# A change to a kernel

A Trainium2 kernel in Tile. Each change is traced through the code before it is run; then its result is given, and at the end why.

## The inputs

From the reference program:

~~~python
kernel_name = 'mk_gnn_resnorm_d4_gnn_r16_8f65f5'
~~~

The reference program's inputs, by name, type and shape:

~~~text
x: float32 [6250, 256]
src: int32 [106250]
dst: int32 [106250]
edge_type_16: int32 [106250]
edge_type_32: int32 [106250]
edge_weight1: float32 [106250, 1]
L0_gnn_W_l: float32 [256, 256]
L0_gnn_b_l: float32 [256]
L0_gnn_W_r: float32 [256, 256]
L0_gnn_gamma: float32 [256]
L0_gnn_beta: float32 [256]
L1_gnn_relvectors: float32 [16, 256]
L1_gnn_w_ih: float32 [768, 256]
L1_gnn_w_hh: float32 [768, 256]
L1_gnn_b_ih: float32 [768]
L1_gnn_b_hh: float32 [768]
L2_gnn_bases: float32 [8, 256, 256]
L2_gnn_w_comp: float32 [32, 8]
L3_gnn_W_qkv: float32 [256, 768]
L3_gnn_W_o: float32 [256, 256]
L3_gnn_ln1_g: float32 [256]
L3_gnn_ln1_b: float32 [256]
L3_gnn_W_i: float32 [256, 1024]
L3_gnn_W_out2: float32 [1024, 256]
L3_gnn_ln2_g: float32 [256]
L3_gnn_ln2_b: float32 [256]
~~~

## The kernel

This version passes the check below. Parts that the changes do not touch are left out, as marked.

~~~python
from contextlib import ExitStack
import numpy as np
import concourse.bass as bass
import concourse.tile as tile
from concourse import mybir
from concourse._compat import with_exitstack
F32 = mybir.dt.float32
F32R = mybir.dt.float32r
BF16 = mybir.dt.bfloat16
I32 = mybir.dt.int32
AF = mybir.ActivationFunctionType
ALU = mybir.AluOpType
# ... lines 13 to 16 left out
PSUM = bass.MemoryType.PSUM
DRAM = bass.MemoryType.DRAM
N, D, E = 6250, 256, 106250
NP = N + 128
K = 16
LB = 43
STEP = 128 * K - LB
G = -(-E // STEP)
# ... lines 25 to 29 left out
WD = WQ + LB + 128
NBAD = 10
# ... lines 32 to 34 left out
    return bass.AP(tensor=ap.tensor, offset=ap.offset, ap=[[0, p]] + [list(s) for s in ap.ap[1:]])
class _Gnn:
    def __init__(self, ctx, tc, a):
        self.ctx, self.tc, self.nc, self.a = ctx, tc, tc.nc, a
    def setup(self):
        nc, a = self.nc, self.a
        cp = self.cp = self.ctx.enter_context(self.tc.tile_pool(name="const", bufs=1))
        dp = self.ctx.enter_context(self.tc.tile_pool(name="dram", bufs=1, space=DRAM))
# ... lines 43 to 45 left out
        self.xq = dp.tile([NP, 4 * D], F32, name="xq")
        self.lanes = dp.tile([G, 4, 128], F32, name="lanes")
        self.pick = dp.tile([G * 4, 128, 2, 4, 128], BF16, name="pick")
# ... lines 49 to 57 left out
        self.slot = ep.tile([128, G, K], I32, name="slot")
# ... lines 59 to 67 left out
        self.ident = cp.tile([128, 128], F32, name="ident")
# ... lines 69 to 72 left out
        raw = cp.tile([128, G + 1], F32, name="raw")
# ... lines 74 to 80 left out
        with self.tc.tile_pool(name="setup", bufs=1) as sp:
# ... lines 82 to 86 left out
        self.w1 = xs.enter_context(self.tc.tile_pool(name="w1", bufs=1))
# ... lines 88 to 125 left out
        st = pool.tile([128, 6], F32, name="st")[0:n]
        nc.vector.bn_stats(st, y)
        mv = pool.tile([128, 2], F32, name="mv")[0:n]
# ... lines 129 to 142 left out
    def layer0(self, background):
# ... lines 144 to 146 left out
        with ExitStack() as ctx:
# ... lines 148 to 179 left out
                        S = sp.tile([128, 128], F32, name="S")
# ... lines 181 to 193 left out
                            pv = ps.tile([128, 2], F32, name="po")
                        S = sp.tile([128, 128], F32, name="S")
# ... lines 196 to 208 left out
                pt = ps.tile([128, 2, 128], F32, name="pt")
# ... lines 210 to 213 left out
                po = ps.tile([128, D], F32, name="po")
# ... lines 215 to 227 left out
                on = wk.tile([128, D], F32, name="on", bufs=2)
                nc.scalar.activation(on, ob, AF.Copy, scale=ss)
                pu = ps.tile([128, 2, 128], F32, name="pt")
# ... lines 231 to 244 left out
            with tc.tile_pool(name="ownp", bufs=1) as op:
# ... lines 246 to 255 left out
            A, B = (self.w1.tile([128, 2], F32, name=n) for n in "AB")
# ... lines 257 to 275 left out
        pt = ps.tile([128, 2, 128], F32, name="pt")[0:G, 0]
# ... lines 277 to 280 left out
    def close_up(self, pp):
# ... lines 282 to 284 left out
        with self.tc.tile_pool(name="close", bufs=1, side="right") as sp:
            for t in range(2):
                n = 4 * min(GB, G - GB * t)
                tile_ = lambda name, dt=I32, w=WD: sp.tile([4 * GB, w], dt, name=name)[0:n]
                def load(name, dt=I32, w=WD + 2):
                    v = tile_(name, dt, w)
                    nc.sync.dma_start(v, a[name][t, 0:n])
                    return v
# ... lines 293 to 306 left out
                sh, n1, m, P = tile_("sh"), tile_("n1", F32, WD + 1), tile_("m"), tile_("P")
# ... lines 308 to 325 left out
                W, A = src[:, 0:WD].bitcast(F32), sh
# ... lines 327 to 340 left out
                P = P[:, 0:WQ]
                def turned(out, v, add=None):
                    pt = pp.tile([128, 4, 128], F32, name="pt")[:, :, 0:n]
# ... lines 344 to 384 left out
        mv = pool.tile([128, 2, 2], F32, name="mvb")
# ... lines 386 to 397 left out
    def activate(self):
        nc, tc, a = self.nc, self.tc, self.a
        A, B = self.AB
# ... lines 401 to 404 left out
        with ExitStack() as ctx:
            pool = lambda n, b, **k: ctx.enter_context(tc.tile_pool(name=n, bufs=b, **k))
            wk, sm, ps = pool("l0k2", 3, reuse_waits="tile"), pool("l0m2", 6), pool("l0p2", 4, space=PSUM)
            ctx.enter_context(tc.manual_schedule(engines=ORDERED))
            xs, rT, pt, mv, hl, yn = self.residuals, {}, {}, {}, {}, {}
            def relu(q):
                rT[q] = wk.tile([128, 2, B3, 128], F32, name="rT")
                for h in range(2):
                    nc.scalar.activation(rT[q][:, h, 0:size(q)], outT[:, q * B3:q * B3 + size(q), h], AF.Relu,
                                         bias=B[:, h:h + 1], scale=A[:, h:h + 1])
# ... lines 415 to 421 left out
            def stats(q):
                mv[q] = sm.tile([128, B3, 2], F32, name="mvs")
                st = sm.tile([128, B3, 6], F32, name="st")
# ... lines 425 to 428 left out
            def root(q):
                nc.scalar.activation(mv[q][:, 0:size(q), 1], mv[q][:, 0:size(q), 1], AF.Sqrt, bias=self.eps(1e-5))
            def shift(q):
                n = size(q)
                nc.vector.reciprocal(mv[q][:, 0:n, 1], mv[q][:, 0:n, 1])
                nc.vector.scalar_tensor_tensor(mv[q][:, 0:n, 0], mv[q][:, 0:n, 0], -1.0, mv[q][:, 0:n, 1], ALU.mult, ALU.mult)
            def norm(q):
                n = size(q)
                nc.scalar.activation(yn[q][:, 0], pt[q][0][:, 0], AF.Identity,
                                     bias=mv[q][:, 0, 0:1], scale=mv[q][:, 0, 1:2])
# ... lines 439 to 443 left out
            def high(q):
                n = size(q)
                hl[q] = wk.tile([128, B3, 2, D], F32R, name="hl")
# ... lines 447 to 459 left out
    def weights1(self, ps):
        nc, tc, a = self.nc, self.tc, self.a
        wp = self.w1
# ... lines 463 to 469 left out
        with tc.tile_pool(name="l1b", bufs=1) as sp:
# ... lines 471 to 477 left out
            for c in range(3):
                pr = ps.tile([128, D], F32, name="po")[0:16]
# ... lines 480 to 488 left out
    def layer1(self):
        nc, tc, a = self.nc, self.tc, self.a
        load = self.weights2()
        with ExitStack() as ctx:
            pool = lambda n, b, **k: ctx.enter_context(tc.tile_pool(name=n, bufs=b, **k))
            wp, ps = pool("l1w", 1), pool("l1p", 1, space=PSUM)
# ... lines 495 to 501 left out
            sp, wk, sm, gp = pool("l1s", 24), pool("l1k", 2), pool("l1m", 4), pool("l1g", 20)
            ctx.enter_context(tc.manual_schedule(engines=ORDERED))
            chunks = [(g, j) for g in range(G) for j in range(OWN)]
            AHEAD = 10
            o, ready = {}, {}
            def fetch(g, j):
# ... lines 508 to 513 left out
                S = sp.tile([128, 128], F32R, name="S")
# ... lines 515 to 518 left out
            def add(g, j):
# ... lines 520 to 522 left out
                t, S, Sb = ready.pop((g, j))
# ... lines 524 to 531 left out
            def rows(g):
                nr = self.node0(g)
                hl = hls[g] = wk.tile([128, 2, D], F32, name="hl", bufs=3)
# ... lines 535 to 540 left out
            def gru(g):
# ... lines 542 to 550 left out
                pt = ps.tile([128, 4, 128], F32, name="pt")
# ... lines 552 to 589 left out
                st = sm.tile([128, 6], F32, name="st6")
                nc.vector.bn_stats(st, y)
                mv = sm.tile([128, 2], F32, name="mv")
# ... lines 593 to 602 left out
            load = load(wk)
# ... lines 604 to 620 left out
    def weights2(self):
        nc, tc, a = self.nc, self.tc, self.a
        st = self.stack2 = ExitStack()
        wp = st.enter_context(tc.tile_pool(name="w2", bufs=1, side="right"))
# ... lines 625 to 629 left out
        def load(pool):
            for b in range(8):
                self.split(pool, bases[:, :, b], a["bases"][b].rearrange("(h p) o -> p h o", p=128))
                yield
            for c in range(0, 3 * D, D):
                self.split(pool, Wqkv[:, :, :, c:c + D], a["Wqkv"].rearrange("(h p) o -> p h o", p=128)[:, :, c:c + D])
                yield
            nc.sync.dma_start(b2, _bc(a["ln2"][1:2]))
            wc = pool.tile([96, 8], F32, name="wc")
            for i in range(3):
                nc.sync.dma_start(wc[32 * i:32 * i + 32], a["wcomp"])
            for i in range(3):
                part = slice(32 * i, 32 * i + 32)
                nc.vector.tensor_copy(wc3[part], wc[part])
                for _ in range(i):
                    nc.vector.tensor_tensor(wc[part], wc[part], wc3[part], ALU.subtract)
                    nc.vector.tensor_copy(wc3[part], wc[part])
            yield
        return load
    def split(self, pool, out, src):
        nc = self.nc
        raw = pool.tile([128, 2, D], F32, name="raw", bufs=1)
        nc.sync.dma_start(raw, src)
        nc.scalar.copy(out[:, 0], raw)
        nc.vector.tensor_tensor(out[:, 1], raw, out[:, 0].bitcast(F32), ALU.subtract)
    def windows(self, pp):
# ... lines 656 to 658 left out
        with self.tc.tile_pool(name="winp", bufs=1) as sp:
# ... lines 660 to 663 left out
                pt = pp.tile([128, 4, 128], F32, name="pt").rearrange("p a b -> p (a b)")[:, 0:(g1 - g0) * K]
# ... lines 665 to 670 left out
    def slots(self, pp):
        nc = self.nc
        with self.tc.tile_pool(name="slotp", bufs=1, side="right") as sp:
# ... lines 674 to 677 left out
            ps = [pp.tile([128, 4, 128], F32, name="pt").rearrange("p a b -> p (a b)")[:, 0:n] for _ in range(2)]
# ... lines 679 to 693 left out
    def layer2(self):
        nc, tc, a = self.nc, self.tc, self.a
        load = self.weights3()
        with ExitStack() as ctx:
            pool = lambda n, b, **k: ctx.enter_context(tc.tile_pool(name=n, bufs=b, **k))
            wp, wk, sm = pool("l2w", 1), pool("l2k", 2), pool("l2m", 4)
            gp = pool("l2g", 13)
# ... lines 701 to 713 left out
            def at(step, rank, f, *args):
                plan.setdefault(step, []).append((rank, f, args))
            class Group:
# ... lines 717 to 816 left out
                def combine(o, q):
                    if q == 0:
                        o.po = ps.tile([128, D], F32, name="po")
# ... lines 820 to 822 left out
                def stats(o, i):
                    if i == 0:
                        o.y = wk.tile([128, D], F32, name="y")
                        nc.vector.scalar_tensor_tensor(o.y, o.po, 0.0, o.x, ALU.max, ALU.add)
                        o.st = sm.tile([128, 6], F32, name="st")
                        nc.vector.bn_stats(o.st, o.y)
                    elif i == 1:
                        o.mv = sm.tile([128, 2], F32, name="mv")
# ... lines 831 to 833 left out
                def norm(o):
# ... lines 835 to 837 left out
                    o.xq = wk.tile([128, 4, D], F32, name="xq")
                    nc.scalar.activation(o.xq[:, 0], o.y, AF.Identity, bias=mv[:, 0:1], scale=mv[:, 1:2])
                def turn(o):
                    o.pt = ps.tile([128, 2, 128], F32, name="pt")
# ... lines 842 to 854 left out
                def query(o, i):
                    if i == 0:
                        o.pq = ps.tile([128, D], F32, name="pt")
# ... lines 858 to 866 left out
                def store_xq(o):
                    nc.vector.tensor_tensor(o.qh[:, 1], o.pq, o.xq[:, 2], ALU.subtract)
                    nc.sync.dma_start(self_.xq[bass.ds(o.row, 128), :], o.xq.rearrange("p h d -> p (h d)"))
            self_ = self
            terms = [(h, b, i, j) for i, js in ((0, (0, 1)), (1, (0,))) for h in range(2) for b in range(8) for j in js]
            small = [(h, i, j) for i, j in ((0, 0), (0, 1), (1, 0)) for h in range(2)]
            groups = [Group(g) for g in range(G)]
            for i in range(8):
                at(OWN * (4 + i) + 11, 9, next, load, None)
# ... lines 876 to 878 left out
    def sort(self):
        nc, tc, a = self.nc, self.tc, self.a
        W = NSORT // 128
        with ExitStack() as ctx:
            pp = ctx.enter_context(tc.tile_pool(name="sortp", bufs=2, space=PSUM))
# ... lines 884 to 888 left out
            sp = ctx.enter_context(tc.tile_pool(name="sort", bufs=1, side="right"))
# ... lines 890 to 895 left out
            pi = sp.tile([128, 1], I32, name="pi")
            nc.gpsimd.iota(pi, pattern=[[0, 1]], base=0, channel_multiplier=1)
            bit = sp.tile([128, 7], I32, name="bit")
            for m in range(7):
                nc.vector.tensor_scalar(bit[:, m:m + 1], pi, m, 1, ALU.logical_shift_right, ALU.bitwise_and)
# ... lines 901 to 916 left out
            def transpose():
                for q in range(W // 512):
                    pt = pp.tile([128, 4, 128], F32, name="pt")
                    for i in range(4):
                        nc.tensor.transpose(pt[:, i], buf[cur][:, (4 * q + i) * 128:(4 * q + i + 1) * 128], self.ident)
                    nc.scalar.copy(buf[1 - cur][:, q * 512:(q + 1) * 512], pt.rearrange("p a b -> p (a b)"))
            for k in range(1, 18):
# ... lines 924 to 926 left out
                elif k < 10:
# ... lines 928 to 930 left out
                elif k == 10:
# ... lines 932 to 962 left out
    def by_source(self, buf, pp):
# ... lines 964 to 971 left out
        at = lambda off, ap: bass.AP(tensor=keys.tensor, offset=keys.offset + off, ap=ap)
        with tc.tile_pool(name="bysrc", bufs=1) as sp:
# ... lines 974 to 976 left out
            nk = sp.tile([128, G], I32, name="nk")
            nc.sync.dma_start(nk, at(LB, [[0, 128], [STEP, G]]))
# ... lines 979 to 986 left out
            nc.vector.tensor_scalar(nk, nk, 13, 0x1FFF, ALU.logical_shift_right, ALU.bitwise_and)
            n3 = self.n3 = cp.tile([128, G + 1], F32, name="n3")
            nc.vector.tensor_copy(n3[:, 0:G], nk)
# ... lines 990 to 993 left out
            nc.vector.tensor_tensor(rel, ef, n3[:, 0:G, None].to_broadcast([128, G, K]), ALU.subtract)
# ... lines 995 to 1004 left out
            for i, j in ((0, 0), (1, K - 1)):
                col = sp.tile([128, G], F32, name=f"col{i}")
                nc.vector.tensor_copy(col, rel[:, :, j])
                pt = pp.tile([128, 4, 128], F32, name="pt")[0:G, 0]
                nc.tensor.transpose(pt, col, self.ident)
                nc.scalar.copy(ft[:, i], pt)
# ... lines 1011 to 1027 left out
    def pickers(self, g, ps, wk):
        nc = self.nc
        sts = []
        for q in range(6):
            for i in range(4):
                c = 4 * q + i
                if c < K:
                    if i == 0:
                        sts.append(wk.tile([128, 2, 4, 128], BF16, name="st", bufs=6))
# ... lines 1037 to 1040 left out
            if q > 1:
                st, n4 = sts[q - 2], min(4, K - 4 * (q - 2))
                pS = ps.tile([128, 4, 128], BF16, name="pS")
                for i in range(n4):
                    nc.tensor.transpose(pS[:, i], st[:, 0, i], self.identb)
                nc.scalar.copy(st[:, 1, 0:n4], pS[:, 0:n4])
                nc.sync.dma_start(self.pick[g * 4 + q - 2][:, :, 0:n4], st[:, :, 0:n4])
            yield
    def weights3(self):
        nc, tc, a = self.nc, self.tc, self.a
        self.stack3 = ExitStack()
        wp = self.stack3.enter_context(tc.tile_pool(name="l3w", bufs=1))
        def load():
            Wo = wp.tile([128, 2, D], F32, name="Wo")
            nc.sync.dma_start(Wo, a["Wo"].rearrange("(h p) o -> p h o", p=128))
            ln1 = wp.tile([128, 2, 2], F32, name="ln1")
            nc.sync.dma_start(ln1, a["ln1"])
# ... lines 1058 to 1067 stand in the diff
                yield
            steps, carry = [], []
            for i in range(2):
                steps.append(wp.tile([128, 8 * K + 1], F32, name=f"steps{i}"))
# ... lines 1072 to 1091 stand in the diff
            ctx.enter_context(tc.manual_schedule(engines=ORDERED | {mybir.EngineType.Pool}))
            plan = {}
            def at(step, rank, f, *args):
# ... lines 1095 to 1101 stand in the diff
                        at(s + j * 4 // 5 + 33, 3, o.add, j)
                    for q in range(NQ):
# ... lines 1104 to 1110 stand in the diff
                        at(s + p, 2, o.query, p)
                        at(s + p + 2, 3, o.multiply, p)
                    at(s + 14, 6, o.limits)
                    at(s + 19, 1, o.scan)
                    at(s + 21, 1, o.up)
                    at(s + 23, 1, o.across)
                    at(s + 25, 6, o.back)
# ... lines 1118 to 1122 left out
                    at(s + 52, 4, o.project)
                    left = G - 1 - g
                    e = s + K * left
                    last = lambda n, *v: e + v[left] if left < len(v) else s + n
                    at(last(54, 53), 0, o.residual)
                    st = last(56, 53)
                    for i in range(2):
# ... lines 1130 to 1159 stand in the diff
                        o.row = nc.values_load(self_.n3i[0:1, g:g + 1], engines=SP, min_val=0, max_val=N,
                                               skip_runtime_bounds_check_because=CHECKED)
                        Q = wk.tile([128, 2, D], F32, name="Q", bufs=2)
                        nc.sync.dma_start(Q.rearrange("p h d -> p (h d)"), self_.xq[bass.ds(o.row, 128), 2 * D:])
                        o.Q = Q.bitcast(F32R)
                        o.s = wk.tile([128, 8, K], F32, name="s", bufs=3)
                    if j % 4 == 0:
# ... lines 1167 to 1176 stand in the diff
                    for j in range(p, min(p + 2, K)):
                        for h in range(2):
                            nc.tensor.matmul(pq[:, j - p], o.ST[j // 4][:, j % 4], o.Q[:, h], start=h == 0, stop=h == 1)
                def multiply(o, p):
                    q, n = p // 4, min(2, K - p)
                    if p % 4 == 0:
                        o.pr[q] = wk.tile([128, 4, D], F32, name="pr")
                    i = p % 4
                    nc.vector.tensor_tensor(o.pr[q][:, i:i + n], o.pq.pop(p)[:, 0:n], o.t[q][:, i:i + n, 0], ALU.mult)
                def reduce(o, q):
                    n = size(q)
# ... lines 1188 to 1194 stand in the diff
                                   self_.step[:, o.g, None, :].to_broadcast([128, 8, K]))
                def scan(o):
                    st, s = steps[o.g % 2], o.s
                    m1 = wk.tile([128, 8, K], F32, name="m1", bufs=1)
                    nc.vector.tensor_tensor_scan(flat(m1), st[:, 0:8 * K], flat(s), -BIG, ALU.add, ALU.max)
                    m = o.m = wk.tile([128, 8, K], F32, name="m")
                    nc.vector.tensor_tensor_scan(flat(m)[:, ::-1], st[:, 1:][:, ::-1], flat(m1)[:, ::-1], -BIG, ALU.add, ALU.max)
                def up(o):
                    pl = o.pl = ps.tile([128, 512], F32, name="pl")
                    nc.tensor.transpose(pl[0:8, 0:128], o.m[:, :, K - 1], self_.ident)
                    nc.tensor.transpose(pl[0:8, 128:256], o.m[:, :, 0], self_.ident)
                def across(o):
                    up = o.pl[0:8, 0:256].rearrange("p (i n) -> p i n", i=2)
                    ca, ln = carry[o.g % 2], o.ln
                    nc.vector.tensor_tensor(ca[:, 0, 1:128], up[:, 0, 0:127], ln[:, 0, 1:128], ALU.add)
                    nc.vector.tensor_tensor(ca[:, 1, 0:127], up[:, 1, 1:128], ln[:, 1, 0:127], ALU.add)
                    co = o.co = wk.tile([8, 2, 128], F32, name="co", bufs=1)
                    nc.vector.tensor_tensor_scan(co[:, 0], ln[:, 2], ca[:, 0], -BIG, ALU.add, ALU.max)
                    nc.vector.tensor_tensor_scan(co[:, 1][:, ::-1], ln[:, 3][:, ::-1], ca[:, 1][:, ::-1], -BIG, ALU.add, ALU.max)
                def back(o):
                    for i in range(2):
                        nc.tensor.transpose(o.pl[:, 256 + 8 * i:264 + 8 * i], o.co[:, i], self_.ident[0:8, 0:8])
                def weigh(o):
# ... lines 1218 to 1223 left out
                        nc.vector.tensor_tensor(m, m, mm[:, i], ALU.max)
                    nc.vector.tensor_tensor(s, s, m, ALU.subtract)
                def exp(o):
                    nc.scalar.activation(o.s, o.s, AF.Exp, scale=1.0 / 32.0 ** 0.5)
                    o.weights(0)
                def weights(o, q):
                    n = size(q)
# ... lines 1231 to 1240 stand in the diff
                    if q:
                        o.weights(q)
                    vw = o.vw[q]
                    w = o.s[:, :, 4 * q:4 * q + n].rearrange("p h j -> p j h")
                    e = nc.gpsimd if q == NQ - 1 else nc.vector
                    e.tensor_tensor(vw[:, 0:n, 0:D].rearrange("p j (h d) -> p j h d", h=8),
                                            o.t[q][:, 0:n, 1].rearrange("p j (h d) -> p j h d", h=8),
                                            w[:, :, :, None].to_broadcast([128, n, 8, 32]), ALU.mult)
                def add(o, j):
                    if j == 0:
                        o.pa = ps.tile([128, D + 8], F32, name="pa")
                    nc.tensor.matmul(o.pa, o.S[j // 4][:, j % 4], o.vw[j // 4][:, j % 4], start=j == 0, stop=j == K - 1)
                def divide(o, i):
                    if i == 0:
                        o.x = nk.tile([128, D], F32, name="x")
                        nc.sync.dma_start(o.x, self_.xq[bass.ds(o.row, 128), 0:D])
                        o.dn = sm.tile([128, 8], F32, name="dn")
                        nc.vector.tensor_scalar(o.dn, o.pa[:, D:], 1e-30, None, ALU.max)
                    elif i == 1:
                        nc.vector.reciprocal(o.dn, o.dn)
                    else:
                        o.att = nk.tile([128, D], F32, name="att")
                        nc.vector.tensor_tensor(heads(o.att), heads(o.pa[:, 0:D]), o.dn[:, :, None].to_broadcast([128, 8, 32]), ALU.mult)
                def turn_att(o):
                    pt = ps.tile([128, 2, 128], F32, name="pt")
                    for h in range(2):
                        nc.tensor.transpose(pt[:, h], o.att[:, h * 128:(h + 1) * 128], self_.ident)
                    o.T = nk.tile([128, 2, 128], F32, name="T")
                    nc.scalar.copy(o.T, pt)
                def project(o):
                    o.po = ps.tile([128, D], F32, name="pt")
                    for h in range(2):
                        nc.tensor.matmul(o.po, o.T[:, h], Wo[:, h], start=h == 0, stop=h == 1)
                def residual(o):
                    o.y = nk.tile([128, D], F32, name="y")
                    nc.vector.tensor_tensor(o.y, o.po, o.x, ALU.add)
                def stats(o, i):
                    if i == 0:
                        o.six = sm.tile([128, 6], F32, name="st6")
                        nc.vector.bn_stats(o.six, o.y)
                    else:
                        o.mv = sm.tile([128, 2], F32, name="mv", bufs=8)
                        nc.vector.bn_aggr(o.mv, o.six)
# ... lines 1284 to 1322 stand in the diff
                        nc.vector.scalar_tensor_tensor(v, v, mv[:, 0:1], g2, ALU.subtract, ALU.mult)
                    elif i == 1:
                        nc.vector.reciprocal(mv[:, 1:2], mv[:, 1:2])
                    else:
                        nc.vector.scalar_tensor_tensor(v, v, mv[:, 1:2], o.x, ALU.mult, ALU.add)
                def shift(o, i):
                    if i == 0:
                        return nc.vector.reciprocal(o.mv[:, 1:2], o.mv[:, 1:2])
                    nc.vector.scalar_tensor_tensor(o.mv[:, 0:1], o.mv[:, 0:1], -1.0, o.mv[:, 1:2], ALU.mult, ALU.mult)
# ... lines 1332 to 1337 stand in the diff
                for _, f, args in sorted(plan[step], key=lambda e: e[0]):
                    f(*args)
    def note(self, col, v, op=ALU.max):
        self.nc.vector.tensor_reduce(self.bad[0:v.shape[0], col:col + 1], v, AX.XY if len(v.shape) == 3 else AX.X, ALU.max)
    def check_destinations(self):
        nc, tc = self.nc, self.tc
        W = NSORT // 128
        with tc.tile_pool(name="chk", bufs=1) as sp:
# ... lines 1346 to 1351 left out
            nc.vector.tensor_tensor(t, d[:, 1:], d[:, 0:W], ALU.subtract)
# ... lines 1353 to 1367 left out
    def check_sources(self):
        nc, tc = self.nc, self.tc
        with tc.tile_pool(name="chk3", bufs=1) as sp:
            c = sp.tile([128, G], F32, name="c")
            nc.vector.tensor_tensor(c, self.n3[:, 1:], self.n3[:, 0:G], ALU.subtract)
# ... lines 1373 to 1377 left out
    def verdict(self):
        nc, tc = self.nc, self.tc
        with tc.tile_pool(name="ver", bufs=1) as sp, tc.tile_pool(name="verp", bufs=1, space=PSUM) as pp:
# ... lines 1381 to 1385 left out
            pr = pp.tile([1, NBAD], F32, name="pr")
            nc.tensor.transpose(pr, col, self.ident[0:NBAD, 0:NBAD])
            one = sp.tile([1, 1], F32, name="one")
            nc.vector.tensor_reduce(one, pr, AX.X, ALU.add)
# ... lines 1390 to 1392 left out
    def general(self):
# ... lines 1394 to 1399 left out
        with ExitStack() as ctx:
            pool = lambda n, b, **k: ctx.enter_context(tc.tile_pool(name=n, bufs=b, **k))
            wp, wk, ps = pool("gw", 1), pool("gk", 1), pool("gp", 1, space=PSUM)
# ... lines 1403 to 1408 left out
            idb = wp.tile([128, 128], F32, name="low")
            nc.vector.tensor_tensor(idb, self.iof, self.iop, ALU.is_lt)
            def load(name, src, shape, **k):
                t = wp.tile(shape, F32, name=name)
                nc.sync.dma_start(t, src)
                return t
            def fill(acc, v):
                w = acc.shape[1]
                z = wp.tile([128, w], F32, name=f"fill{w}")
                nc.vector.memset(z, v)
                with tc.For_i(0, TR, 128) as i:
                    nc.sync.dma_start(acc[bass.ds(i, 128), :], z)
            def chunk(i, key):
                e = wk.tile([128, 4], I32, name="e")
                nc.sync.dma_start(e, a["edges"][bass.ds(i, 128), :])
# ... lines 1424 to 1427 left out
                pt = ps.tile([128, 128], F32, name="pt")
                nc.tensor.transpose(pt, kb, self.ident)
                M = wk.tile([128, 128], F32, name="M")
# ... lines 1431 to 1435 left out
                nc.vector.tensor_tensor(r[:, 1:2], r[:, 1:2], kf, ALU.subtract)
                nc.vector.tensor_tensor(r[:, 1:2], r[:, 1:2], r[:, 0:1], ALU.mult)
                nc.vector.tensor_tensor(r[:, 1:2], r[:, 1:2], kf, ALU.add)
                row = wk.tile([128, 1], I32, name="row")
                nc.vector.tensor_copy(row, r[:, 1:2])
                return e, M, row
# ... lines 1442 to 1445 left out
            def combine(acc, row, M, v, op=ALU.add):
                w = v.shape[1]
                t = fetch(f"r{w}", acc, row, w)
# ... lines 1449 to 1455 left out
                put(acc, row, t)
            def put(acc, row, t):
                nc.gpsimd.indirect_dma_start(out=acc, out_offset=bass.IndirectOffsetOnAxis(ap=row, axis=0),
# ... lines 1459 to 1463 left out
            def rows(name, table, i, n, w):
                t = wk.tile([128, w], F32, name=name)
                nc.sync.dma_start(t[0:n], table[bass.ds(i, n), :])
                return t
            def turned(name, v, n):
                w = v.shape[1] // 128
                t = wk.tile([128, w, 128], F32, name=name)
                for h in range(w):
                    pt = ps.tile([128, 128], F32, name="pt")
                    nc.tensor.transpose(pt[:, 0:n], v[0:n, h * 128:(h + 1) * 128], self.ident[0:n, 0:n])
                    nc.vector.tensor_copy(t[:, h, 0:n], pt[:, 0:n])
                return t
            def product(out, terms, n):
                for i, (l, r) in enumerate(terms):
                    nc.tensor.matmul(out[0:n], l[:, 0:n], r, start=i == 0, stop=i == len(terms) - 1)
            def norm(y, n, eps):
                mv = self.norm_stats(wk, y[0:n], eps)
                nc.vector.tensor_scalar(y[0:n], y[0:n], mv[:, 0:1], mv[:, 1:2], ALU.subtract, ALU.mult)
# ... lines 1482 to 1484 left out
            with tc.For_i(0, EC, 128) as i:
                e, M, row = chunk(i, 1)
# ... lines 1487 to 1489 left out
                combine(accs[D + 1], row, M, v)
            Wl, Wr = load("gWl", w2(a["WlT"]), [128, 2, D]), load("gWr", w2(a["WrT"]), [128, 2, D])
            bl = load("gbl", _bc(a["bl"]), [128, D])
            gam, bet = load("ggam", _bc(a["bn"][0:1]), [128, D]), load("gbet", _bc(a["bn"][1:2]), [128, D])
            tot = wp.tile([128, 2, D], F32, name="gtot")
            nc.vector.memset(tot, 0.0)
            def sage(i, n):
# ... lines 1497 to 1500 left out
                nc.vector.reciprocal(d[0:n], d[0:n])
                nc.vector.tensor_scalar(g[0:n, 0:D], g[0:n, 0:D], d[0:n], None, ALU.mult)
                gT, xT = turned("gT", g[:, 0:D], n), turned("xT", x, n)
                po = ps.tile([128, D], F32, name="po")
                product(po, list(zip(two(gT), two(Wl))) + list(zip(two(xT), two(Wr))), n)
                o = wk.tile([128, D], F32, name="o")
                nc.vector.tensor_tensor(o[0:n], po[0:n], bl[0:n], ALU.add)
# ... lines 1508 to 1512 left out
                nc.vector.reciprocal(d[0:n], d[0:n])
                nc.vector.tensor_scalar(o[0:n], o[0:n], d[0:n], None, ALU.mult)
                nc.vector.tensor_tensor(tot[0:n, 0], tot[0:n, 0], o[0:n], ALU.add)
                nc.sync.dma_start(mid[bass.ds(i, n), :], o[0:n])
            blocks(sage)
            onem = wp.tile([128, 128], F32, name="onem")
            nc.vector.memset(onem, 1.0)
            mean = wp.tile([128, 2, D], F32, name="gmean")
            def total(j):
                po = ps.tile([128, D], F32, name="po")
                nc.tensor.matmul(po, onem, tot[:, j], start=True, stop=True)
                nc.vector.tensor_scalar(mean[:, j], po, 1.0 / N, None, ALU.mult)
            total(0)
            def spread(i, n):
                o = rows("o", mid, i, n, D)
                nc.vector.tensor_tensor(o[0:n], o[0:n], mean[0:n, 0], ALU.subtract)
# ... lines 1529 to 1547 left out
            with tc.For_i(0, EC, 128) as i:
                e, M, row = chunk(i, 1)
# ... lines 1550 to 1555 left out
            def gru(i, n):
# ... lines 1557 to 1561 left out
                for out, l, W, b in ((gi, rT, Wih, bih), (gh, hT, Whh, bhh)):
                    for c in range(3):
                        po = ps.tile([128, D], F32, name="po")
# ... lines 1565 to 1582 left out
            with tc.For_i(0, EC, 128) as i:
                e, M, row = chunk(i, 1)
# ... lines 1585 to 1594 left out
            def rgcn(i, n):
# ... lines 1596 to 1598 left out
                po = ps.tile([128, D], F32, name="po")
# ... lines 1600 to 1607 left out
                    pc = ps.tile([128, D], F32, name="po")
# ... lines 1609 to 1614 left out
            with tc.For_i(0, EC, 128) as i:
                e, M, row = chunk(i, 0)
# ... lines 1617 to 1628 left out
                    pt = ps.tile([128, 128], F32, name="pt")
# ... lines 1630 to 1635 left out
            with tc.For_i(0, EC, 128) as i:
                e, M, row = chunk(i, 0)
# ... lines 1638 to 1645 left out
            Wo, Wi = load("gWo", w2(a["Wo"]), [128, 2, D]), load("gWi", w2(a["Wi"]), [128, 2, 1024])
            Wu = load("gWu", w2(a["Wu"]), [128, 8, D])
            lns = [load(f"gln{i}", _bc(r), [128, D]) for i, r in enumerate(
                (a["lnr"][0:1], a["lnr"][1:2], a["ln2"][0:1], a["ln2"][1:2]))]
            def last(i, n):
                g = rows("g264", accs[D + 8], i, n, D + 8)
                x = rows("x", xs[2], i, n, D)
                d = wk.tile([128, 8], F32, name="s8")
                nc.vector.tensor_scalar(d[0:n], g[0:n, D:], 1e-30, None, ALU.max)
                nc.vector.reciprocal(d[0:n], d[0:n])
                o = wk.tile([128, D], F32, name="o")
                nc.vector.tensor_tensor(heads(o)[0:n], heads(g[:, 0:D])[0:n], d[0:n, :, None].to_broadcast([n, 8, 32]), ALU.mult)
                oT = turned("gT", o, n)
                po = ps.tile([128, D], F32, name="po")
                product(po, list(zip(two(oT), two(Wo))), n)
                p = wk.tile([128, D], F32, name="sq")
                nc.vector.tensor_tensor(p[0:n], po[0:n], x[0:n], ALU.add)
                norm(p, n, 1e-12)
                nc.vector.tensor_tensor(p[0:n], p[0:n], lns[0][0:n], ALU.mult)
                nc.vector.tensor_tensor(p[0:n], p[0:n], lns[1][0:n], ALU.add)
                pT = turned("xT", p, n)
                u = wk.tile([128, 1024], F32, name="u1024")
                for c in range(4):
                    pi = ps.tile([128, D], F32, name="po")
                    product(pi, [(pT[:, k], Wi[:, k, c * D:(c + 1) * D]) for k in range(2)], n)
                    nc.scalar.activation(u[0:n, c * D:(c + 1) * D], pi[0:n], AF.Gelu)
                uT = turned("zT", u, n)
                po = ps.tile([128, D], F32, name="po")
                product(po, list(zip(two(uT), two(Wu))), n)
                y = wk.tile([128, D], F32, name="y")
                nc.vector.tensor_tensor(y[0:n], po[0:n], p[0:n], ALU.add)
                norm(y, n, 1e-12)
                nc.vector.tensor_tensor(y[0:n], y[0:n], lns[2][0:n], ALU.mult)
                nc.vector.tensor_tensor(y[0:n], y[0:n], lns[3][0:n], ALU.add)
                nc.vector.tensor_tensor(y[0:n], y[0:n], x[0:n], ALU.add)
                norm(y, n, 1e-5)
                nc.sync.dma_start(a["out"][bass.ds(i, n), :], y[0:n])
# ... lines 1683 to 1740 left out
def _layout(x, src, dst, edge_type_16, edge_type_32, edge_weight1, **w):
    src, dst = np.asarray(src), np.asarray(dst)
    pick = STEP * np.arange(G)[:, None] + np.arange(128 * K)[None]
# ... lines 1744 to 1750 left out
        at = STEP * np.arange(2 * GB)[:, None] + (0 if same else WQ) * np.arange(4)[None]
# ... lines 1752 to 1806 left out
~~~

## The check

Each version is built for the chip and then run in the instruction-level simulator with its race detector on. The run must end, and the outputs must be finite and agree with the reference within bounds. A version can fail by a data race, a semaphore race, a deadlock, NaN or inf, wrong values, a read of memory that it has not written, or a refusal by the build. The simulator fills memory that was never written with NaN and refuses most reads of bytes that still belong to an earlier tile. Tile gives a tile its slot at its first write; tiles of one tag take their slots in the order in which the code first writes them, while other ready work may be reordered; a deadlock over slots is found when the kernel is built.

## Change 1, to the kernel above

~~~diff
--- before.py
+++ after.py
@@ -1058,10 +1058,6 @@
             g2 = wp.tile([128, D], F32, name="g2")
             nc.sync.dma_start(g2, _bc(a["ln2"][0:1]))
             yield
-            Wi = wp.tile([128, 2, 1024], F32, name="Wi")
-            for h in range(2):
-                nc.sync.dma_start(Wi[:, h], a["Wi"][128 * h:128 * h + 128])
-                yield
             Wu = wp.tile([128, 8, D], F32, name="Wu")
             for h in range(0, 8, 4):
                 nc.sync.dma_start(Wu[:, h:h + 4], a["Wu"].rearrange("(h p) o -> p h o", p=128)[:, h:h + 4])
@@ -1072,20 +1068,23 @@
                 nc.vector.memset(steps[i][:, 8 * K:], -BIG)
                 carry.append(wp.tile([8, 2, 128], F32, name=f"carry{i}"))
                 nc.vector.memset(carry[i], -BIG)
-            self.w3 = Wo, Wi, Wu, ln1, g2, steps, carry
+            self.w3 = Wo, Wu, ln1, g2, steps, carry
             yield
         return load()
     def layer3(self):
         nc, tc, a = self.nc, self.tc, self.a
         NQ = -(-K // 4)
-        AHEAD = 8
+        AHEAD = 6
+        PAIRED = (G - 5) // 2 * 2
         self.eps(1e-12)
         with ExitStack() as ctx:
             pool = lambda n, b, **k: ctx.enter_context(tc.tile_pool(name=n, bufs=b, reuse_waits="tile", **k))
-            wk, sm, nk = pool("l3k", 2), pool("l3m", 3), pool("l3n", 2)
-            gp = pool("l3g", 11)
+            wp, wk, sm, nk = pool("l3v", 1), pool("l3k", 2), pool("l3m", 3), pool("l3n", 2)
+            gp = pool("l3g", 10)
             ps = pool("l3p", 1, space=PSUM)
-            Wo, Wi, Wu, ln1, g2, steps, carry = self.w3
+            Wo, Wu, ln1, g2, steps, carry = self.w3
+            Wi = wp.tile([128, 2, 2, 1024], F32R, name="Wi")
+            small = [(h, i, j) for i, j in ((0, 0), (0, 1), (1, 0)) for h in range(2)]
             flat = lambda v: v.rearrange("p h j -> p (h j)")
             heads = lambda v: v.rearrange("p (h d) -> p h d", h=8)
             size = lambda q: min(4, K - 4 * q)
@@ -1095,7 +1094,7 @@
                 plan.setdefault(step, []).append((rank, f, args))
             class Group:
                 def __init__(o, g):
-                    o.g, o.t, o.st, o.ST, o.S, o.vw, o.pq, o.pr = g, {}, {}, {}, {}, {}, {}, {}
+                    o.g, o.t, o.st, o.ST, o.S, o.vw, o.pq, o.pr, o.u = g, {}, {}, {}, {}, {}, {}, {}, {}
                     s = K * g
                     for j in range(K):
                         at(s + j - AHEAD, 0, o.fetch, j)
@@ -1104,7 +1103,7 @@
                         at(s + 4 * q - 11, 0, o.sources, q)
                         at(s + 4 * q - 7, 5, o.turn, q)
                         at(s + 4 * q + 5, 4, o.reduce, q)
-                        at(s + 3 * q + 21, 5, o.pick, q)
+                        at(s + 3 * q + 22, 5, o.pick, q)
                         at(s + 3 * q + 27, 5, o.spread, q)
                         at(s + (31, 34, 36, 37)[q], 4, o.scale, q)
                     for p in range(0, K, 2):
@@ -1130,30 +1129,44 @@
                         at(st, 2 + i, o.stats, i)
                     at(last(60, 54), 7, o.root, 1e-12)
                     ce = last(64, 55)
-                    at(ce, 4.5, o.center, 0)
-                    at(ce + 1, 1, o.center, 1)
-                    at(last(66, 57), 4, o.turn_pre)
-                    wi, n = last(69, 59, 55), 4 if left < 2 else 2
-                    for c in range(0, 8, n):
-                        at(wi + c, 4, o.widen, c, n)
-                    na = last(75, 66, 60)
-                    for c in range(9):
-                        at(na + (c // 2 if left < 2 else c), 4, o.narrow, c)
-                    st = last(87, 72, 66, 52)
+                    for i in range(3):
+                        at(ce + (i > 1), (4.5, 4.7, 0)[i], o.center, i)
+                    at(last(67, 57), 4, o.turn_pre)
+                    if g < PAIRED and g % 2 == 0:
+                        late = 16
+                    elif g < PAIRED:
+                        late = 0
+                        at(s + 70, 2.5, o.split)
+                        at(s + 77, 4.2, o.keep)
+                        for c in range(8):
+                            at(s + 72 + 4 * c, 4, o.widen2, c)
+                        for n in range(16):
+                            at(s + 80 + n // 4 * 8 + (0, 1, 3, 4)[n % 4], 4.3, o.narrow2, n)
+                        at(s + 107, 4, o.copy2)
+                    else:
+                        late = 0
+                        wi, n = last(0, 59, 55, 38, 29, 20), 4 if left < 2 else 2
+                        for c in range(0, 8, n):
+                            at(wi + c, 4, o.widen, c, n)
+                        na = last(0, 66, 60, 45, 36, 27)
+                        for c in range(9):
+                            at(na + c // 2, 4, o.narrow, c)
+                    s += late
+                    st = last(108, 72, 66, 52, 42, 33)
                     for i in range(2):
-                        at(st, 3 * i, o.stats, i)
-                    at(last(92, 73, 73, 54), 7, o.root, 1e-12)
-                    se = last(99, 75, 75, 59, 49)
+                        at(st, 2.5 + 2.5 * i, o.stats, i)
+                    at(last(108, 73, 73, 54, 44, 44), 7, o.root, 1e-12)
+                    se = last(115, 75, 75, 59, 49, 48)
                     for i in range(3):
                         at(se, 2 + 1.5 * i, o.second, i)
-                    st = last(102, 76, 76, 60, 51)
+                    st = last(118, 76, 76, 60, 51, 50)
                     for i in range(2):
                         at(st, 2.5 + i, o.stats, i)
-                    at(last(108, 77, 77, 73, 54), 7, o.root, 1e-5)
-                    sh = last(112, 78, 78, 75, 58)
+                    at(last(124, 77, 77, 73, 54, 54), 7, o.root, 1e-5)
+                    sh = last(128, 78, 78, 75, 58, 58)
                     for i in range(2):
                         at(sh, 2.5 + 1.5 * i, o.shift, i)
-                    at(last(114, 79, 79, 76, 60), 6, o.store)
+                    at(last(130, 79, 79, 76, 60, 60), 6, o.store)
                 def fetch(o, j):
                     g, q = o.g, j // 4
                     if j == 0:
@@ -1167,10 +1180,10 @@
                         o.t[q] = gp.tile([128, 4, 2, D], F32, name="t")
                     self_.gather(o.t[q][:, j % 4].rearrange("p h d -> p (h d)"), self_.kv[0:N], self_.idx3[:, g, j:j + 1])
                 def sources(o, q):
-                    o.st[q] = wk.tile([128, 4, 128], BF16, name="st", bufs=3)
+                    o.st[q] = wk.tile([128, 4, 128], BF16, name="st")
                     nc.sync.dma_start(o.st[q][:, 0:size(q)], self_.pick[o.g * 4 + q][:, 1, 0:size(q)])
                 def turn(o, q):
-                    o.ST[q] = wk.tile([128, 4, 128], F32R, name="ST", bufs=4)
+                    o.ST[q] = wk.tile([128, 4, 128], F32R, name="ST", bufs=3)
                     nc.scalar.copy(o.ST[q][:, 0:size(q)], o.st[q][:, 0:size(q)])
                 def query(o, p):
                     pq = o.pq[p] = ps.tile([128, 2, D], F32, name="pq", bufs=3)
@@ -1188,7 +1201,7 @@
                     nc.vector.tensor_reduce(o.s[:, :, 4 * q:4 * q + n].rearrange("p h j -> p j h"),
                                             o.pr.pop(q)[:, 0:n].rearrange("p j (h d) -> p j h d", h=8), AX.X, ALU.add)
                 def limits(o):
-                    o.ln = wk.tile([8, 4, 128], F32, name="ln")
+                    o.ln = wk.tile([8, 4, 128], F32, name="ln", bufs=1)
                     src = self_.lanes[o.g]
                     nc.sync.dma_start(o.ln, bass.AP(tensor=src.tensor, offset=src.offset, ap=[[0, 8], [128, 4], [1, 128]]))
                     nc.scalar.copy(steps[o.g % 2][:, 0:8 * K].rearrange("p (h j) -> p h j", h=8),
@@ -1231,10 +1244,10 @@
                     vw = o.vw[q] = wk.tile([128, 4, D + 8], F32, name="vw", bufs=3)
                     nc.scalar.copy(vw[:, 0:n, D:], o.s[:, :, 4 * q:4 * q + n].rearrange("p h j -> p j h"))
                 def pick(o, q):
-                    o.st[q] = wk.tile([128, 4, 128], BF16, name="sb", bufs=3)
+                    o.st[q] = wk.tile([128, 4, 128], BF16, name="sb")
                     nc.sync.dma_start(o.st[q][:, 0:size(q)], self_.pick[o.g * 4 + q][:, 0, 0:size(q)])
                 def spread(o, q):
-                    o.S[q] = wk.tile([128, 4, 128], F32, name="S", bufs=4)
+                    o.S[q] = wk.tile([128, 4, 128], F32, name="S", bufs=3)
                     nc.scalar.copy(o.S[q][:, 0:size(q)], o.st[q][:, 0:size(q)])
                 def scale(o, q):
                     n = size(q)
@@ -1284,39 +1297,73 @@
                 def root(o, e):
                     nc.scalar.activation(o.mv[:, 1:2], o.mv[:, 1:2], AF.Sqrt, bias=self_.eps(e))
                 def center(o, i):
-                    if i == 0:
-                        return nc.vector.reciprocal(o.mv[:, 1:2], o.mv[:, 1:2])
-                    nc.vector.tensor_scalar(o.y, o.y, o.mv[:, 0:1], o.mv[:, 1:2], ALU.subtract, ALU.mult)
+                    if i < 2:
+                        return o.shift(i)
+                    nc.scalar.activation(o.y, o.y, AF.Identity, bias=o.mv[:, 0:1], scale=o.mv[:, 1:2])
                 def turn_pre(o):
-                    pre = o.pre = nk.tile([128, 2, 128], F32, name="pre")
+                    n = o.g % 2 if o.g < PAIRED else 0
+                    if n:
+                        o.pre, o.hl = groups[o.g - 1].pre, groups[o.g - 1].hl
+                    else:
+                        o.pre = nk.tile([128, 2, 2, 128], F32, name="pre")
+                        if o.g < PAIRED:
+                            o.hl = nk.tile([128, 2, 2, 2, 128], F32R, name="hl")
                     pt = ps.tile([128, 512], F32, name="pl")[:, 0:256].rearrange("p (h n) -> p h n", h=2)
                     for h in range(2):
                         nc.tensor.transpose(pt[:, h], o.y[:, h * 128:(h + 1) * 128], self_.ident)
                     for h in range(2):
-                        nc.scalar.activation(pre[:, h], pt[:, h], AF.Identity, bias=ln1[:, h, 1:2], scale=ln1[:, h, 0:1])
+                        nc.scalar.activation(o.pre[:, h, n], pt[:, h], AF.Identity, bias=ln1[:, h, 1:2], scale=ln1[:, h, 0:1])
+                    if o.g < PAIRED:
+                        nc.scalar.copy(o.hl[:, 0, :, n], o.pre[:, :, n])
+                def split(o):
+                    nc.vector.tensor_tensor(o.hl[:, 1], o.pre, o.hl[:, 0].bitcast(F32), ALU.subtract)
+                def keep(o):
+                    o.pu = ps.tile([128, 2, D], F32, name="pu")
+                    for n in range(2):
+                        for h in range(2):
+                            nc.tensor.matmul(o.pu[:, n, h * 128:(h + 1) * 128], o.pre[:, h, n], self_.ident,
+                                             start=n + h == 0, stop=False)
+                def widen2(o, c):
+                    if c % 2 == 0:
+                        o.pi = ps.tile([128, 2, D], F32, name="pi")
+                    for k, (h, i, j) in enumerate(small):
+                        nc.tensor.matmul(o.pi[:, c % 2], Wi[:, i, h, c * 128:(c + 1) * 128],
+                                         o.hl[:, j, h].rearrange("p g n -> p (g n)"), start=k == 0, stop=k == 5)
+                    if c % 2:
+                        o.u[c // 2] = nk.tile([128, 2, D], F32, name="u", bufs=3)
+                        nc.scalar.activation(o.u[c // 2], o.pi, AF.Gelu)
+                def narrow2(o, n):
+                    c, i = n // 2, n % 2
+                    nc.tensor.matmul(o.pu[:, i], o.u[c // 2][:, c % 2, i * 128:(i + 1) * 128], Wu[:, c], start=False, stop=n == 15)
+                def copy2(o):
+                    y = nk.tile([128, 2, D], F32, name="yb")
+                    nc.scalar.copy(y, o.pu)
+                    for p, i in ((groups[o.g - 1], 0), (o, 1)):
+                        p.y = y[:, i]
+                        p.load_x()
+                def load_x(o):
+                    o.x = nk.tile([128, D], F32, name="xb", bufs=3)
+                    nc.sync.dma_start(o.x, self_.xq[bass.ds(o.row, 128), D:2 * D])
                 def widen(o, c, n):
-                    if c == 0:
-                        o.u = nk.tile([128, 8, 128], F32, name="u")
-                    if n == 2:
-                        pi = ps.tile([128, 2, 128], F32, name="pi")
-                    else:
-                        pi = ps.tile([128, 2, D], F32, name="pq", bufs=3).rearrange("p i (j n) -> p (i j) n", j=2)
+                    if c % 4 == 0:
+                        o.u[c // 4] = nk.tile([128, 2, D], F32, name="u", bufs=3).rearrange("p i (j n) -> p (i j) n", j=2)
+                    pi = ps.tile([128, 2, D], F32, name="pi" if n == 2 else "pq", bufs=1 if n == 2 else 3)
+                    pi = pi.rearrange("p i (j n) -> p (i j) n", j=2)[:, 0:n]
                     for i in range(n):
                         for h in range(2):
-                            nc.tensor.matmul(pi[:, i], Wi[:, h, (c + i) * 128:(c + i + 1) * 128], o.pre[:, h],
+                            nc.tensor.matmul(pi[:, i], self_.Wi[:, h, (c + i) * 128:(c + i + 1) * 128], o.pre[:, h, 0],
                                              start=h == 0, stop=h == 1)
-                    nc.scalar.activation(o.u[:, c:c + n], pi, AF.Gelu)
+                    nc.scalar.activation(o.u[c // 4][:, c % 4:c % 4 + n], pi, AF.Gelu)
                 def narrow(o, c):
                     if c == 0:
-                        o.po = ps.tile([128, D], F32, name="pu")
+                        o.po = ps.tile([128, 2, D], F32, name="pu")[:, 0]
                     if c < 8:
-                        return nc.tensor.matmul(o.po, o.u[:, c], Wu[:, c], start=c == 0, stop=False)
+                        return nc.tensor.matmul(o.po, o.u[c // 4][:, c % 4], Wu[:, c], start=c == 0, stop=False)
                     for h in range(2):
-                        nc.tensor.matmul(o.po[:, h * 128:(h + 1) * 128], o.pre[:, h], self_.ident, start=False, stop=h == 1)
-                    o.y = nk.tile([128, D], F32, name="y2", bufs=3)
+                        nc.tensor.matmul(o.po[:, h * 128:(h + 1) * 128], o.pre[:, h, 0], self_.ident, start=False, stop=h == 1)
+                    o.y = gp.tile([128, 4, 2, D], F32, name="t")[:, 0, 0]
                     nc.scalar.copy(o.y, o.po)
-                    o.x = nk.tile([128, D], F32, name="xb")
-                    nc.sync.dma_start(o.x, self_.xq[bass.ds(o.row, 128), D:2 * D])
+                    o.load_x()
                 def second(o, i):
                     v, mv = o.y, o.mv
                     if i == 0:
@@ -1332,6 +1379,20 @@
                 def store(o):
                     nc.scalar.activation(o.y, o.y, AF.Identity, bias=o.mv[:, 0:1], scale=o.mv[:, 1:2])
                     nc.sync.dma_start(a["out"][bass.ds(o.row, 128), :], o.y)
+            def load(i):
+                self_.raw = nk.tile([128, 2, D], F32, name="u", bufs=3).rearrange("p i n -> p (i n)")
+                nc.sync.dma_start(self_.raw, a["Wi"][128 * (i // 2):128 * (i // 2) + 128, i % 2 * 512:i % 2 * 512 + 512])
+            def parts(i):
+                to = lambda j: Wi[:, j, i // 2, i % 2 * 512:i % 2 * 512 + 512]
+                nc.scalar.copy(to(0), self_.raw)
+                nc.vector.tensor_tensor(to(1), self_.raw, to(0).bitcast(F32), ALU.subtract)
+            def whole():
+                self_.Wi = gp.tile([128, 4, 2, D], F32, name="t").rearrange("p i j n -> p (i j n)").rearrange("p (h n) -> p h n", h=2)
+                nc.sync.dma_start(self_.Wi, a["Wi"].rearrange("(h p) n -> p h n", p=128))
+            for i in range(4):
+                at(40 + 8 * i, 0, load, i)
+                at(46 + 8 * i, 4, parts, i)
+            at(K * (G - 1) + 5, 0, whole)
             self_ = self
             groups = [Group(g) for g in range(G)]
             for step in sorted(plan):
~~~

### Trace

1. The diff, hunk by hunk.
- weights3: `Wi` leaves pool `l3w` (8 KiB) and `w3`.
- Header: `AHEAD` 8 to 6, `PAIRED`, a new pool `l3v`, `gp` 11 to 10, an F32R `Wi` [128,2,2,1024], and the list `small`.
- Group plan: `pick` moves from +21 to +22. There are new steps for `center`, `turn_pre`, `split`, `keep`, `widen2`, `narrow2`, `copy2`, and later tail steps.
- Buffers: `st`, `sb` 3 to 2; `ST`, `S` 4 to 3; `ln` to 1.
- Tail functions: `pre` is enlarged. `hl`, `yb`, `u` (2 KiB, 3 slots) and `xb` (3 slots) appear. PSUM tags `pi` and `pu` become full banks. `y` of unpaired groups moves to tag `t`.
- End: `load`, `parts`, `whole` and their steps.

2. Constants. STEP = 2048 - 43 = 2005 and G = ceil(106250/2005) = 53. PAIRED = 48//2*2 = 48, so groups 0 to 47 are paired and 48 to 52 are single. `e = s + K * left` = 16*52 = 832 for every group. `last` reads `s` when called, so `s += late` shifts the later fallback steps of an even group by 16, which aligns them with its odd partner. `e` does not move.

3. Reduced slots.
- `st`: loaded at s+4q-11, turned at s+4q-7, reused from s+4q-3. It closes.
- `ST`: made at s+4q-7, last used by `query` at s+4q+2, slot wanted at s+4q+5. It closes.
- `sb`: picked at 3q+22, spread at 3q+27, slot wanted at 3q+28. The move from +21 is what closes this one.
- `S`: q=0 is last used by `add(3)` at s+35, and q=3 is written at s+36.
- `ln`: s+14 to s+23, next at s+30.

4. `t` with 10 slots. One is taken every 4 steps, so a slot returns after 40. Fetch of q=0 is at s-6, its `scale` at s+31, and the slot is wanted at s+34. For q=3 the figures are s+6, s+37 and s+46. At the end `whole` is at 832+5 = 837, number 211 on the tag counting by step. Its slot belonged to number 201, g=50 q=1, scaled at 800+34 = 834. The last fetch tile at 838 takes number 202's slot, released at 836. The single `y` at 863 takes number 203's, released at 837. These close.

5. `Wi` parts. `load(i)` runs at 40, 48, 56, 64 and `parts(i)` at 46, 54, 62, 70. The first `widen2` is g=1 at 16+72 = 88, so all quarters of both halves are written first. The single groups use `self_.Wi`, loaded at 837. The first reader is g=48 at 832+20 = 852.

6. Space per partition. Growth: new `Wi` 16, `hl` 8, `pre` 2, `yb` 4, `xb` 1 KiB. Savings: old `Wi` 8, one `t` 8, `st`+`sb` 2, `ST`+`S` 4, `ln`'s second slot 1 KiB ([8,4,128] F32 is 2 KiB a slot, so in fact 2), `u` 2, `y2` 3 KiB. Net is 31 - 29 = +2 KiB. The total cannot be formed from the printed lines. PSUM tags: `pq` 3, and `pl`, `pa`, `pt`, `pi`, `pu` one each, is 8 banks. It fits.

7. Do the start flags of `pu` and `pi` lose data? `keep` sets start only for n+h == 0. The Trainium skill's PSUM page says this clears the bits of the whole bank and not the data. The other three column ranges then overwrite, and `narrow2` with start=False adds. In `pi`, the start for c odd clears the bits of the finished c even group, whose data stays. Both are sound. Moving width is 256, within one bank.

8. `pre` and `hl`. The even group makes them at s_even+67 and the odd one fills its half at s_odd+67. `split` at +70 and `keep` at +77 follow. `widen2` reads `hl` until s_odd+100. Two slots, a new tile each 32 steps: closed.

9. `u` in a pair: written at s+76, 84, 92, 100. `narrow2` for n = 0..3 is at 80, 81, 83, 84. The last four, n = 12..15, are at 80+24+(0,1,3,4) = 104, 105, 107, 108. Slot reuse of `u[0]` at 100 comes after 84. The slots close.

10. Does `copy2` see the finished sum? It is `at(s + 107, 4, o.copy2)`. `narrow2` n=14 is at step 107 with rank 4.3, and n=15 at step 108. `sorted(plan[step], key=lambda e: e[0])` puts rank 4 first. So `nc.scalar.copy(y, o.pu)` is traced before both matmuls with c = n//2 = 7. Column half i=0 lacks `u[3][:, 1]` times `Wu[:, 7]`, and so does i=1. Hidden units 896 to 1023 are missing for all 48 paired groups. Tile orders those matmuls after the copy as a write after a read, so there is no race. On a chip the values would simply be partial, and nothing later puts the term back: `stats` runs at 108, rank 2.5, on `y`.

11. The same late matmuls against slots of `pu`. Between pairs, the next `keep` is at s+32+77 = s+109, after n=15 at 108, so one slot suffices there. At the handover to single groups, take g=47: s = 752, so `copy2` is at 859, n=14 at 859 rank 4.3, n=15 at 860. For g=48, left = 4 and `na = last(0, 66, 60, 45, 36, 27)` = 832+27 = 859. `at(na + c // 2, 4, o.narrow, c)` puts c=0 and c=1 at 859, rank 4.

12. Order at step 859 on TensorE: `narrow(0)` and `narrow(1)` of g=48 (rank 4), then `narrow2(14)` of g=47 (rank 4.3). `narrow(0)` executes `ps.tile([128, 2, D], F32, name="pu")`, whose first write needs the only slot of that tag (`pool("l3p", 1, ...)`). That slot is freed only when every access to g=47's `pu` is done, n=14 and n=15 included. Those two stand behind `narrow(0)` in the code's order. Layer3 runs under `tc.manual_schedule(engines=ORDERED | {Pool})`. If TensorE is in `ORDERED`, the first write waits for instructions behind it on its own queue, which is a cycle. The definition of `ORDERED` is left out; the hand-ranked plan has its matmuls placed step by step.

13. Remaining handover. `pi`: g=47's c=7 and g=48's c=0 both stand at 852 rank 4, with g=47 inserted first and the sort stable. `u` of g=48 at 852 takes `u[1]`'s slot (last read 844), and at 856 `u[2]`'s (last read 852). g=49 at 861 takes `u[3]`'s, last read at 860. `xb`: g=46 and g=47 at 859, g=48 at 863 on the third slot, g=49 at 872 after `second` at 867. `yb` holds until the store at s+130, and its slot returns 64 steps after s+107. All close.

14. Weighing. The new operands are legal and the reduced buffers hold. The fault is the end of `narrow2`, two matmuls past `copy2`. It has two effects. The copy is partial on any schedule. The `pu` handover at step 859 is a slot cycle under TensorE order and would be met earlier, since a slot deadlock is found while building. If TensorE were free to reorder, n=14 and n=15 could go first and the partial copy would remain. The forecast is a deadlock on tag `pu` between groups 47 and 48, with the partial copy as the alternative.

Verdict before the run: it deadlocks (chance of passing: 3 in 100).

### Result

The version deadlocked.

~~~text
DeadlockException: Deadlock detected!
Tile xb_55572 (needed by I-55573, InstDMACopy from kernel.py::1346) is waiting for a slot of tag 'xb' (without tag= or offset=, a tile's tag is its name) of pool 'l3n' (bufs=3); all of that tag's slots are held by xb_55408, xb_55410, xb_55460.
Tile pu_55412 (needed by I-55413, InstMatmult from kernel.py::1361) is waiting for a slot of tag 'pu' (without tag= or offset=, a tile's tag is its name) of pool 'l3p' (bufs=1); all of that tag's slots are held by pu_54990.
Tile sb_55470 (needed by I-55471, InstDMACopy from kernel.py::1248) is waiting for a slot of tag 'sb' (without tag= or offset=, a tile's tag is its name) of pool 'l3k' (bufs=2); all of that tag's slots are held by sb_55389, sb_55430.
If the tiles on a line above must be live at the same time, raise bufs= for their tag or give some of them another tag.
  line 1864, in kernel: with tile.TileContext(nc) as tc:
~~~

## Trying a fix

Steps 10 to 12 found this. On the message's second line pu_55412, narrow(0) of g=48, waits for pu_54990 of g=47, bufs=1; the xb and sb lines likely follow from it. Every narrow2 must precede copy2; starting at s+78 supplies that without moving the tail.

~~~diff
--- before.py
+++ after.py
@@ -1142,5 +1142,5 @@
                             at(s + 72 + 4 * c, 4, o.widen2, c)
                         for n in range(16):
-                            at(s + 80 + n // 4 * 8 + (0, 1, 3, 4)[n % 4], 4.3, o.narrow2, n)
+                            at(s + 78 + n // 4 * 8 + (0, 1, 3, 4)[n % 4], 4.3, o.narrow2, n)
                         at(s + 107, 4, o.copy2)
                     else:
~~~

The last narrow2 falls at s+106, before copy2 at s+107. For g=47 copy2 stands at 859, rank 4, and is inserted before narrow(0) of g=48, so the stable sort frees pu first. The first narrow2 at s+78 still follows keep at 77 and the Gelu at 76, and each u is released two steps sooner. The left-out ranks and the SBUF total remain the main risk, and a tail slot could still fail. Chance of passing: 87 in 100.

The patched version passed the check.

The pass confirms that `narrow2` starting at s+78 removes the slot cycle at the handover and leaves correct values; the patched version was not run on a chip. It cures the fault by moving the matmuls and adds no wait. It gives up two steps of distance between each Gelu and its first `narrow2`. The other place would be a later `copy2`, with the pair's own `stats`, which stands at s+108 with rank 2.5, and the `narrow` of group 48 moved behind it.

## Why change 1 failed

The stated check decides the case: a tile gets its slot at its first write, and tiles of one tag are first written in code order. Where TensorE keeps the code's order, a single-slot accumulator therefore needs its last matmul ahead of the next tile's first matmul, and its copy must not stand behind work that waits for that next tile.

Before the change, every group ended its own accumulation with the copy: `narrow` traced its copy at c=8, after all its matmuls. The change split these into `narrow2` and `copy2`, placed apart.

On a chip. The build stops while the instructions are being ordered, so no program exists and nothing reaches a chip.

The trace in hindsight. The forecast was right. Steps 11 and 12 decided it. The result bears out the wait that step 12 made conditional on TensorE keeping the order; the definition of `ORDERED` stays left out.

Step 1 says that `u` and `xb` "appear": both tags were there before, and only the size of `u` and the slot counts change.

Step 3, "The move from +21 is what closes this one": at +21, `spread(q)` and `pick(q+2)` share step and rank, and `spread(q)` is inserted first, so it already preceded the reuse.

Step 4, "number 211", counts from 0: 208 + 3 fetch tiles precede `whole`. The slots it names as 201, 202 and 203 are 202, 203 and 204; its release steps stand.

Step 10, "Column half i=0": `pu[:, i]` selects a group of the pair, not a column half. Its second fault, `copy2` before n=14 and n=15, stands in the code but was never run by itself; the patched version lacks it.

To carry over. When a hand-ranked schedule gives a one-slot PSUM accumulator a multi-step chain, list the step and rank of its last matmul, its copy, and the next tile's first write, and do so at the handover between two kinds of group as well as inside the steady loop.
